# A change to a kernel

A Trainium2 kernel in Tile for eight cores. Each change is traced through the code before it is run; then its result is given, and at the end why.

## The inputs

From the reference program:

~~~python
kernel_name = 'mk_sandwich_d1_jaxref_r8_be3f50'
~~~

The reference program's inputs, by name, type and shape, before any split over the cores:

~~~text
L0_attn_x: bfloat16 [8, 1024, 128]
L0_attn_Wq: bfloat16 [512, 128]
L0_attn_Wk: bfloat16 [512, 128]
L0_attn_Wv: bfloat16 [512, 128]
L0_attn_Wo: bfloat16 [128, 512]
L0_ffn_router_prob: bfloat16 [4, 256, 4]
L0_ffn_norm_w: bfloat16 [128]
L0_ffn_norm_b: bfloat16 [128]
L0_ffn_q_w: bfloat16 [128, 128]
L0_ffn_q_b: bfloat16 [128]
L0_ffn_k_w: bfloat16 [128, 128]
L0_ffn_k_b: bfloat16 [128]
L0_ffn_v_w: bfloat16 [128, 128]
L0_ffn_v_b: bfloat16 [128]
L0_ffn_o_w: bfloat16 [128, 128]
L0_ffn_o_b: bfloat16 [128]
~~~

## The kernel

This version passes the check below. Parts that the changes do not touch are left out, as marked.

~~~python
import numpy as np
import ml_dtypes
from concourse import mybir
import concourse.bass as bass
from concourse.replica_groups import get_cc_xor_peer_info
F32 = mybir.dt.float32
BF = mybir.dt.bfloat16
ALU = mybir.AluOpType
ACTF = mybir.ActivationFunctionType
# ... lines 10 to 15 stand in the diff
C_END = C_CENTER + 512
def _consts():
    ident = np.eye(128, dtype=np.float32)
    perm = np.zeros((128, 128), np.float32)
    for j in range(128):
        perm[j ^ 8, j] = 1.0
    place = np.zeros((2, 128, 128), np.float32)
    for g in range(2):
        for h in range(4):
            for r in range(16):
                place[g, 64 * g + 16 * h + r, 32 * h + r] = 1.0
    hmask = np.zeros((128, 4), np.float32)
    for h in range(4):
        hmask[32 * h:32 * h + 32, h] = 1.0
    tri = np.zeros((128, 2, 64), np.float32)
    for a in range(2):
        for p in range(64):
            tri[: min(128, 2 * p + a + 1), a, p] = 1.0
    center = np.zeros((128, 4, 128), np.float32)
    for e in range(4):
        m = 128 >> e
        center[:m, e, :] = -1.0 / 128.0
        center[:m, e, :m] += np.eye(m)
    mats = np.concatenate([ident, perm, place[0], place[1], hmask, tri.reshape(128, 128),
                           center.reshape(128, 512)], axis=1)
    small = np.zeros((128, 8), np.float32)
    for e in range(4):
        small[: 128 >> e, e] = 1.0
    for h in range(4):
        small[32 * h + 16, 4] = 1.0
    small[:, 5] = -0.5
    d = np.arange(128) % 32
    inv = 1.0 / 10000.0 ** (2.0 * d / 64.0)
    ang = inv[:, None] * np.arange(1024)[None, :]
    sign = np.where((np.arange(128) % 64) < 32, -1.0, 1.0)[:, None]
    cos = np.cos(ang).reshape(128, 4, 1, 256)
# ... lines 52 to 58 stand in the diff
        self.ops, self.tile = [], None
    def alloc(self):
        self.tile = self.pool.tile(self.shape, self.dt, name=self.kind, tag=self.kind, bufs=self.bufs)
    def __getitem__(self, k):
        return self.tile[k]
class _Op:
    def __init__(self, engs, fn, ready, anchor, name):
        self.engs, self.fn, self.ready, self.anchor, self.name = engs, fn, ready, anchor, name
        self.preds, self.succs, self.bufs = {}, {}, []
        self.end = self.eng = None
UNITS = [(0, 0), (0, 1), (0, 2), (0, 3), (1, 0), (1, 1), (1, 2), (1, 3), (2, 0), (3, 0), (2, 1), (3, 1), (2, 2), (3, 2), (2, 3), (3, 3)]
ALL2 = [("2", e, g, [j]) for j in range(0, 8) for e, g in ((0, 0), (0, 1), (1, 0))]
ALL2 += [("2", 2, 0, [j, j + 1]) for j in (0, 2, 4, 6)]
ALL2 += [("2", 3, 0, [0, 1, 2, 3]), ("2", 3, 0, [4, 5, 6, 7])]
# ... lines 73 to 78 stand in the diff
class _Graph:
    def __init__(self):
        self.ops, self.writer, self.readers = [], {}, {}
    def op(self, engs, fn, r=(), w=(), ready=0.0, anchor=None, name=""):
        o = _Op(engs, fn, ready, anchor, name)
        for k in list(r) + list(w):
            b = k[0] if isinstance(k, tuple) else k
            if isinstance(b, _Buf) and b not in o.bufs:
                o.bufs.append(b)
                b.ops.append(o)
        for k in r:
            if k in self.writer:
                o.preds[self.writer[k]] = 1
            self.readers.setdefault(k, {})[o] = 1
        for k in w:
            if k in self.writer:
                o.preds[self.writer[k]] = 1
            o.preds.update(self.readers.get(k, {}))
            self.writer[k] = o
            self.readers[k] = {}
        o.preds.pop(o, None)
        for p in o.preds:
            p.succs[o] = 1
        self.ops.append(o)
        return o
    def schedule(self, horizon):
        ops = self.ops
        for o in reversed(ops):
            c = min(o.engs.values())
            lst = (o.anchor if o.anchor is not None else horizon) - (0.0 if o.anchor is not None else c)
# ... lines 109 to 111 left out
        free = {"P": 0.0, "A": 0.0, "V": 0.0, "G": 0.0, "D": 0.0}
        allocs = {}
        todo = list(ops)
# ... lines 115 to 118 left out
        while avail:
            best = {}
            for o in avail:
                slot = 0.0
                for b in o.bufs:
                    prev = allocs.setdefault(b.kind, [])
                    if b not in prev and len(prev) >= b.bufs:
                        slot = max([slot] + [99e9 if x.end is None else x.end + LAT[x.eng] for x in prev[-b.bufs].ops])
# ... lines 127 to 129 left out
                for e, c in o.engs.items():
                    t = max(o.ready, slot, free[e])
                    for p in o.preds:
                        t = max(t, p.end + (SELF[e] if p.eng == e else LAT[p.eng]))
                    if opt is None or t + c + BIAS[e] < opt[0] + opt[2] + BIAS[opt[1]]:
                        opt = (t, e, c)
                best.setdefault(opt[1], []).append((opt[0], o.lst, opt[2], o))
            assert best, [o.name or hex(id(o)) for o in avail]
            pick = None
            for e, cand in best.items():
                t0 = min(x[0] for x in cand)
                x = min((x for x in cand if x[0] <= t0 + 0.1), key=lambda x: (x[1], x[0]))
                if pick is None or x[0] < pick[1][0]:
                    pick = (e, x)
            e, (t, _, c, o) = pick
            o.eng, o.start, o.end = e, t, t + c
            free[e] = o.end
            o.new = [b for b in o.bufs if b not in allocs[b.kind]]
            for b in o.new:
                allocs[b.kind].append(b)
            order.append(o)
            avail.remove(o)
            for s in o.succs:
                npred[s] -= 1
                if not npred[s]:
                    avail.append(s)
        assert len(order) == len(ops), [o.name for o in ops if o.end is None][:20]
        return order
def kernel(tc, ins, outs):
# ... lines 159 to 184 stand in the diff
    ENG = {"A": A, "V": V, "G": G, "P": T, "D": SP}
    nosync = mybir.DependencyInfo(mybir.DependencyClass.NoSync, mybir.DependencyReason.DATA)
    graph = _Graph()
    op = graph.op
    def mm(shape, dt=F32):
        return _Buf("mm", ps_mm, 2, shape, dt)
    def wk(kind, shape, dt, bufs):
        return _Buf(kind, wp, bufs, shape, dt)
    def cA(n):
        return 0.05 + n * 0.000833
    def cV(n, rate=1, ptr=False):
        return (n / rate + (125 if ptr else 65)) / 960.0
    def cP(*ns):
        return sum(max(0.03, n / 2000.0) for n in ns)
    def copy(eng, o, i):
        if eng is A:
            A.copy(o, i)
        else:
            eng.tensor_copy(out=o, in_=i)
    def affine(eng, o, i, scale, bias):
        if eng is A:
            A.activation(o, i, ACTF.Identity, bias=bias, scale=1.0 if scale is None else scale)
        elif scale is None:
            eng.tensor_scalar(out=o, in0=i, scalar1=bias, scalar2=None, op0=ALU.add)
        else:
            eng.tensor_scalar(out=o, in0=i, scalar1=scale, scalar2=bias, op0=ALU.mult, op1=ALU.add)
    x_sb = cp.tile([128, 4, 2, 128], BF, name="x_sb")
    x_v = ins["L0_attn_x"][0].rearrange("(c p t) e -> c p (t e)", p=128, t=2)
    mats = cp.tile([128, C_END], BF, name="mats")
    w_nat = {n: cp.tile([128, 4, 128], BF, name="nat_" + n) for n in ("Wq", "Wk", "Wv")}
    def load_w(eng, n):
        eng.dma_start(out=w_nat[n][:].rearrange("p t e -> p (t e)"),
                      in_=ins["L0_attn_" + n][:, :].rearrange("(p t) e -> p (t e)", t=4))
    rope = cp.tile([128, 4, 2, 256], BF, name="rope")
    rope_dv = rope_d[:, :].rearrange("p (c k t) -> p c k t", c=4, k=2)
    wo_nat = cp.tile([128, 512], BF, name="nat_Wo")
    small = cp.tile([128, 8], F32, name="small")
    f_nat = cp.tile([128, 4, 128], BF, name="f_nat")
    cols = cp.tile([128, 5], BF, name="cols")
    SP.dma_start(out=x_sb[:, 0].rearrange("p t e -> p (t e)"), in_=x_v[0])
    A.dma_start(out=mats[:, 0:256], in_=mats_d[:, 0:256])
    load_w(SP, "Wq")
    load_w(A, "Wk")
    SP.dma_start(out=rope[:, 0:1], in_=rope_dv[:, 0:1])
    load_w(A, "Wv")
    A.dma_start(out=small[:], in_=small_d[:, :])
    SP.dma_start(out=mats[:, 256:C_END], in_=mats_d[:, 256:C_END])
    SP.dma_start(out=x_sb[:, 1].rearrange("p t e -> p (t e)"), in_=x_v[1])
    SP.dma_start(out=rope[:, 1:4], in_=rope_dv[:, 1:4])
    for c in range(2, 4):
        SP.dma_start(out=x_sb[:, c].rearrange("p t e -> p (t e)"), in_=x_v[c])
    SP.dma_start(out=wo_nat[:], in_=ins["L0_attn_Wo"][:, :])
    for i, n in enumerate(("q", "k", "v", "o")):
        SP.dma_start(out=f_nat[:, i, :], in_=ins[f"L0_ffn_{n}_w"][:, :])
    with nc.allow_non_contiguous_dma(reason="tiny bias vectors"):
        for i, n in enumerate(("norm_w", "norm_b", "q_b", "v_b", "o_b")):
            SP.dma_start(out=cols[:, i:i + 1], in_=ins["L0_ffn_" + n][:].unsqueeze(1))
    R_X = [2.5, 5.5, 7.5, 8.0]
    R_ID, R_W, R_ROPE, R_LATE = 3.0, {"Wq": 3.3, "Wk": 3.7, "Wv": 4.5}, [4.0, 7.0, 7.0, 7.0], 12.0
    ident = mats[:, C_IDENT:C_IDENT + 128]
    perm = mats[:, C_PERM:C_PERM + 128]
    place = [mats[:, C_PLACE:C_PLACE + 128], mats[:, C_PLACE + 128:C_PLACE + 256]]
    hmask = mats[:, C_HMASK:C_HMASK + 4]
    tri = mats[:, C_TRI:C_TRI + 128]
    center = mats[:, C_CENTER:C_CENTER + 512]
    expo_t = cp.tile([128, 1], F32, name="expo")
    expo = expo_t[:]
    NQ = 6
    qbd = [cp.tile([128, 2, 256], BF, name=f"qbd{k}") for k in range(NQ)]
    zeros = cp.tile([128, 512], BF, name="zeros")
    vaug = cp.tile([128, 8, 8, 65], BF, name="vaug")
    v2aug = cp.tile([128, 8, 8, 17], BF, name="v2aug")
    kT = [cp.tile([128, 1024], BF, name=f"kT{p}") for p in range(4)]
    k2T = cp.tile([128, 2, 1024], BF, name="k2T")
    negA = [cp.tile([128, 2, 128], BF, name=f"negA{i}") for i in range(2)]
    attn2 = [cp.tile([128, 2, 128], BF, name=f"attn2_{e}") for e in range(4)]
    recs = cp.tile([128, 64 + 30], F32, name="recs")
    ptl = [cp.tile([128, 2, 512], BF, name=f"ptl{i}") for i in range(3)]
    acc2 = ps_a2.tile([128, 30, 17], F32, name="acc2")
    warm = cp.tile([128, 8], F32, name="warm")
    def zero(t, pat):
# ... lines 266 to 271 stand in the diff
    op({"A": 1.4}, lambda e: A.activation(warm[:], zeros[:, 0:8], ACTF.Exp), r=["zeros"])
    op({"G": 0.3}, lambda e: G.memset(vaug[:, :, :, 64:65], 1.0), w=[("v", j) for j in range(8)])
    for i in range(3):
        op({"G": 0.3}, lambda e, i=i: G.memset(ptl[i][:, 1].rearrange("p (b t) -> p b t", b=4)[:, :, 0:64], 0.0),
           w=[("ptl", i)])
    op({"G": 0.3}, lambda e: G.memset(v2aug[:, :, :, 16:17], 1.0), w=[("v2", j) for j in range(8)])
    for i in range(2):
        op({"G": 0.14}, zero(negA[i], "p a t -> p (a t)"), w=[("negA", i)])
    for e_ in range(1, 4):
        op({"G": 0.14}, zero(attn2[e_], "p a t -> p (a t)"), w=[("attn2", e_)])
    op({"P": 0.45}, lambda e: T.matmul(acc2[:].rearrange("p a d -> p (a d)"), lhsT=zeros[:, 0:128], rhs=zeros[:, 0:510],
                                       start=True, stop=False, skip_group_check=True), r=["zeros"], w=["acc2"])
    def stats(src_key, src_fn, tag, centered=False):
        st, mv = wk("st" + tag, [128, 2, 6], F32, 2), wk("mv" + tag, [128, 2, 2], F32, 4)
        for a in range(2):
            op({"V": cV(128)}, lambda e, a=a: V.bn_stats(out=st[:, a, :], in_=src_fn(a)), r=[src_key], w=[st] if a == 0 else [(st, 1)])
        for a in range(2):
            op({"V": 0.075}, lambda e, a=a: V.bn_aggr(out=mv[:, a, :], in_=st[:, a, :]),
               r=[st, (st, 1)], w=[mv] if a == 0 else [(mv, 1)])
        return mv
    def rsqrt(src, tag, s1, s2, bufs=4):
        va, r = wk("va" + tag, [128, 2], F32, 2), wk("r" + tag, [128, 2], F32, bufs)
        if s2 is None:
            op({"V": 0.07}, lambda e: V.tensor_scalar(out=va[:], in0=src[:, :, 1], scalar1=s1, scalar2=None, op0=ALU.add),
               r=[src, (src, 1)], w=[va])
        else:
            op({"V": 0.07}, lambda e: V.tensor_scalar(out=va[:], in0=src[:, :, 1], scalar1=s1, scalar2=s2,
                                                      op0=ALU.mult, op1=ALU.add), r=[src, (src, 1)], w=[va])
        op({"G": 0.66}, lambda e: G.tensor_tensor(out=r[:], in0=va[:], in1=expo.to_broadcast([128, 2]), op=ALU.pow),
           r=[va, "expo"], w=[r])
        return r
    xnT = [cp.tile([128, 256], BF, name=f"xnT{c}") for c in range(4)]
    wT = {}
    def ln(c):
        xc = x_sb[:, c]
        op({"D": 0.0}, lambda e: None, w=[("x", c)], ready=R_X[c] - 2.2)
        mv = stats(("x", c), lambda a: xc[:, a, :], "x")
        r = rsqrt(mv, "x", EPS, None)
        xn = wk("xn", [128, 2, 128], BF, 2)
        for a in range(2):
            op({"V": 0.22, "G": 0.77}, lambda e, a=a: e.tensor_scalar(out=xn[:, a, :], in0=xc[:, a, :], scalar1=mv[:, a, 0:1],
                                                           scalar2=r[:, a:a + 1], op0=ALU.subtract, op1=ALU.mult),
               r=[("x", c), mv, (mv, 1), r], w=[xn] if a == 0 else [(xn, 1)])
        pt = mm([128, 2, 128], BF)
        def tr(e):
            for a in range(2):
                T.transpose(pt[:, a, :], xn[:, a, :], ident)
        op({"P": cP(128, 128)}, tr, r=[xn, (xn, 1)], w=[pt], ready=R_ID)
        op({"A": cA(256), "V": cV(256)}, lambda e: copy(e, xnT[c][:].rearrange("e (p a) -> e a p", a=2), pt[:]),
           r=[pt], w=[("xnT", c)], name=f"xnT{c}")
    def wt(name, variants):
        pt = _Buf("s", ps_s, 2, [128, 2, 4, 128], BF)
        for i, (idm, sfx) in enumerate(variants):
            def tr(e, i=i, idm=idm):
                for t in range(4):
                    T.transpose(pt[:, i, t, :], w_nat[name][:, t, :], idm)
            op({"P": 4 * 0.1}, tr, w=[(pt, i)], ready=max(R_ID, R_W[name]))
            w = wT[name + sfx] = cp.tile([128, 512], BF, name="T_" + name + sfx)
            op({"A": cA(512), "V": cV(512)}, lambda e, i=i, w=w: copy(
# ... lines 331 to 333 left out
    def swap_group(c, pg):
        qs, qw = (wk(n, [128, GROUP, 2, 256], BF, 6 // GROUP) for n in ("qs", "qw"))
        for i in range(GROUP):
            pa = mm([128, 2, 256])
            sl = slice(128 * (GROUP * pg + i), 128 * (GROUP * pg + i) + 128)
# ... lines 339 to 349 left out
    def qk(c, p):
        sl = slice(128 * p, 128 * p + 128)
        ta, tb = (wk(n, [128, 2, 256], BF, 4) for n in ("ta", "tb"))
        if c < ROT:
            for k, (sfx, t) in enumerate((("", ta), ("R", tb))):
                pa = mm([128, 2, 256])
# ... lines 356 to 360 left out
                op({"V": cV(512)}, lambda e, pa=pa, t=t, k=k: V.tensor_tensor(
                    out=t[:], in0=pa[:], in1=rope[:, c, k:k + 1, :].to_broadcast([128, 2, 256]), op=ALU.mult),
                   r=[pa], w=[t], ready=R_ROPE[c], name=f"rope{c}{p}")
# ... lines 364 to 368 left out
                op({"V": cV(512, 2), "G": 1.24}, lambda e, src=src, t=t, k=k: e.tensor_tensor(
                    out=t[:], in0=src[:, i], in1=rope[:, c, k:k + 1, :].to_broadcast([128, 2, 256]), op=ALU.mult),
                   r=[src, (src, i)], w=[t], ready=R_ROPE[c], name=f"rope{c}{p}")
        op({"V": cV(256, 2), "G": 0.62}, lambda e: e.tensor_tensor(
            out=kT[p][:, 256 * c:256 * c + 256], in0=ta[:, 1, :], in1=tb[:, 1, :], op=ALU.add), r=[ta, tb],
           w=[("k", c, p)])
        for b in range(2):
            rs = slice(64 * b, 64 * b + 64)
            op({"V": cV(256, 2), "G": 0.62}, lambda e, b=b, rs=rs: e.tensor_tensor(
                out=qbd[qix[c, p]][rs, b, :], in0=ta[rs, 0, :], in1=tb[rs, 0, :], op=ALU.add),
               r=[ta, tb], w=[("q", qix[c, p])] if b == 0 else [("qh", qix[c, p])])
    def vproj(c):
        for a in range(2):
            pv = mm([128, 8, 64])
# ... lines 383 to 387 left out
    woT = cp.tile([128, 4, 128], BF, name="woT")
    fT = cp.tile([128, 5, 128], BF, name="fT")
    owT = cp.tile([128, 4, 128], BF, name="owT")
    qbias = cp.tile([128, 2], F32, name="qbias")
    colf = cp.tile([128, 5], F32, name="colf")
    wseg = cp.tile([128, 3, 4], F32, name="wseg")
    obB = cp.tile([128, 128], BF, name="obB")
    def late():
        op({"D": 0.0}, lambda e: None, w=["late"], ready=R_LATE - 2.2)
        pt = mm([128, 4, 128])
# ... lines 398 to 419 left out
        op({"V": 0.07}, lambda e: V.tensor_copy(out=qbias[:], in_=pb[:]), r=[pb], w=["qbias"])
        op({"V": 0.07}, lambda e: V.tensor_copy(out=colf[:], in_=cols[:]), r=["late"], w=["colf"])
        for i in range(3):
            k = (0, 1, 3)[i]
            op({"V": 0.12}, lambda e, i=i, k=k: V.tensor_scalar(out=wseg[:, i, :], in0=small[:, 0:4], scalar1=colf[:, k:k + 1],
                                                           scalar2=None, op0=ALU.mult), r=["colf"], w=[("wseg", i)])
        op({"V": 0.1, "G": 0.3}, lambda e: e.tensor_copy(out=obB[:], in_=cols[:, 4:5].to_broadcast([128, 128])),
           r=["late"], w=["obB"])
    nlast = [0]
    def step1(c, p, jj, anchor, acc):
# ... lines 430 to 444 left out
        if last:
# ... lines 446 to 456 left out
            op({"V": cV(256, 2), "G": 0.6}, lambda e: e.tensor_tensor(out=lo, in0=lo, in1=mk, op=ALU.mult),
               w=[("ptl", i)])
            op({"V": cV(256, 2), "G": 0.6}, lambda e: e.tensor_tensor(out=hi, in0=hi, in1=mk, op=ALU.mult),
               w=[("ptlh", i)])
            rd = [("ptl", i), ("ptlh", i)]
            pt = t
        else:
            pt = wk("pt", [128, 2, 512], BF, 8)
            op({"A": cA(1024)}, lambda e: A.activation(pt[:], s[:], ACTF.Exp, scale=0.125), r=[s], w=[pt], anchor=anchor)
            rd = [pt]
        def pvf(e):
            first = None
            for u in range(2):
                j = jj + u
                for b in range(2):
                    for a in range(2):
# ... lines 473 to 475 left out
                        if j == 0:
                            if first is None:
                                first = m_
                            else:
                                tc.add_manual_dep(m_.ins, first.ins.name, nosync, reason="bank clear first")
        op({"P": 0.3}, pvf, r=rd + [("v", jj), ("v", jj + 1), "a1"], w=[acc], name=f"pv{c}{p}{jj}")
    def fin(c, p, acc):
        rec = recs[:, 16 * c + 4 * p:16 * c + 4 * p + 4]
        at = wk("at", [128, 4, 64], BF, 16)
        op({"V": 0.1}, lambda e: V.reciprocal(out=rec, in_=acc[:, :, 64]), r=[acc], w=[("rec", c, p)])
        op({"V": cV(256)}, lambda e: V.tensor_tensor(out=at[:], in0=acc[:, :, 0:64],
                                                     in1=rec.unsqueeze(2).to_broadcast([128, 4, 64]), op=ALU.mult),
           r=[acc, ("rec", c, p)], w=[at, "a1"])
        pt = mm([128, 2, 128], BF)
# ... lines 490 to 493 left out
        aT = wk(f"aT{p}", [128, 2, 128], BF, 4)
        op({"A": cA(256), "V": cV(256, 2)}, lambda e: copy(e, aT[:], pt[:]), r=[pt], w=[aT])
        return aT
    x1k, tck = {}, {}
    k0bd = cp.tile([128, 2, 4, 64], BF, name="k0bd")
    q2bd = {}
    def post(c, aTs):
        po = mm([128, 2, 128])
# ... lines 502 to 506 left out
        mv = stats(po, lambda a: po[:, a, :], "o")
        r = rsqrt(mv, "o", EPS, None)
        x1 = x1k[c] = cp.tile([128, 2, 128], F32, name=f"x1_{c}")
        for a in range(2):
            op({"V": 0.263}, lambda e, a=a: V.scalar_tensor_tensor(
                out=x1[:, a, :], in0=po[:, a, :], scalar=r[:, a:a + 1], in1=x_sb[:, c, a, :], op0=ALU.mult, op1=ALU.add),
               r=[po, r, ("x", c)], w=[("x1", c, a)])
        op({"V": 0.0}, lambda e: None, r=[("x1", c, 0), ("x1", c, 1)], w=[("x1", c)])
        mt = stats(("x1", c), lambda a: x1[:, a, :], "t")
        rz = rsqrt(mt, "z", 1.0 + EPS, EPS * EPS)
        z = wk("z", [128, 2, 128], BF, 2)
        for a in range(2):
            op({"V": 0.256}, lambda e, a=a: e.tensor_scalar(out=z[:, a, :], in0=x1[:, a, :], scalar1=mt[:, a, 0:1],
                                                            scalar2=rz[:, a:a + 1], op0=ALU.subtract, op1=ALU.mult),
               r=[("x1", c), mt, (mt, 1), rz], w=[z] if a == 0 else [(z, 1)])
        pz = mm([128, 2, 128], BF)
# ... lines 523 to 526 left out
        zT = wk("zT", [128, 256], BF, 4)
# ... lines 528 to 533 left out
            op({"V": 0.256, "G": 0.77}, lambda e, a=a: e.tensor_scalar(
                out=tc_[:, a, :], in0=x1[:, a, :], scalar1=mt[:, a, 0:1], scalar2=rt[:, a:a + 1], op0=ALU.subtract,
                op1=ALU.mult), r=[("x1", c), mt, (mt, 1), rt], w=[("tc", c, a)])
        nh = 8 >> c
# ... lines 538 to 545 left out
        pv = mm([128, 2, 8, 16])
# ... lines 547 to 553 left out
        if c == 0:
            for g in range(2):
                op({"G": 0.6}, lambda e, g=g: G.tensor_tensor(
                    out=k0bd[:, g], in0=k2T[:, g, 0:64].unsqueeze(1).to_broadcast([128, 4, 64]),
                    in1=hmask.unsqueeze(2).to_broadcast([128, 4, 64]), op=ALU.mult), r=[("k2", 0)], w=[("k0bd", g)])
        for g in range((nh + 3) // 4):
            pq, qp = mm([128, 256]), wk("qp", [128, 256], BF, 5)
            op({"P": cP(256)}, lambda e, pq=pq, g=g: T.matmul(pq[:], lhsT=fT[:, g, :], rhs=zT[:], start=True, stop=True),
               r=[zT, "fT"], w=[pq])
            op({"A": cA(256), "V": cV(256, 1, True)}, lambda e, pq=pq, qp=qp, g=g: affine(
                e, qp[:], pq[:], None, qbias[:, g:g + 1]), r=[pq, "qbias"], w=[qp])
            mx = wk("mx", [128, 2, 4], F32, 5)
            s0 = mm([128, 2, 4, 64])
            def s0f(e, s0=s0, qp=qp, g=g):
                for a in range(2):
                    T.matmul(s0[:, a, 0:hh, :].rearrange("p h k -> p (h k)"), lhsT=qp[:, 128 * a:128 * a + 128],
                             rhs=k0bd[:, g, 0:hh, :].rearrange("p h k -> p (h k)"), start=True, stop=True)
            op({"P": cP(64 * hh, 64 * hh)}, s0f, r=[qp, ("k0bd", g)], w=[s0])
            op({"V": cV(128 * hh)}, lambda e, s0=s0, mx=mx: V.tensor_reduce(
                out=mx[:, :, 0:hh], in_=s0[:, :, 0:hh, :], axis=AX.X, op=ALU.max), r=[s0], w=[mx])
            na = negA[g]
            op({"V": 0.07}, lambda e, mx=mx, na=na: V.tensor_scalar(
                out=na[:].rearrange("p a (h r) -> p a h r", h=4)[:, :, 0:hh, 16], in0=mx[:, :, 0:hh],
                scalar1=-1.0, scalar2=-SHIFT_SLACK, op0=ALU.mult, op1=ALU.add), r=[mx], w=[("negA", g)])
            pq2 = mm([128, 256])
            def qf(e, pq2=pq2, g=g, na=na):
                T.matmul(pq2[:], lhsT=fT[:, g, :], rhs=zT[:], start=True, stop=False, skip_group_check=True)
                for a in range(2):
                    T.matmul(pq2[:, 128 * a:128 * a + 128], lhsT=na[:, a, :], rhs=ident, start=False, stop=(a == 1),
                             skip_group_check=True)
            op({"P": cP(256, 128, 128)}, qf, r=[zT, "fT", ("negA", g)], w=[pq2])
            qb = q2bd[c, g] = cp.tile([128, hh, 256], BF, name=f"q2bd{c}_{g}")
            op({"V": cV(256 * hh, 1, True)}, lambda e, pq2=pq2, qb=qb, g=g: V.scalar_tensor_tensor(
                out=qb[:], in0=pq2[:].unsqueeze(1).to_broadcast([128, hh, 256]), scalar=qbias[:, g:g + 1],
                in1=hmask[:, 0:hh].unsqueeze(2).to_broadcast([128, hh, 256]), op0=ALU.add, op1=ALU.mult),
               r=[pq2, "qbias"], w=[("q2", c, g)], name=f"q2bd{c}{g}")
    abase = [0, 16, 24, 28]
    def step2(e_, g, js, anchor):
        nh = 8 >> e_
        hh = min(nh, 4)
        w = hh * 256
        tot = w * len(js)
        s = _Buf("s", ps_s, 2, [128, 2, 512], F32)
        pt = wk("pt", [128, 2, 512], BF, 8)
        def qkf(e):
            qv = q2bd[e_, g][:].rearrange("p h t -> p (h t)")
            sv = s[:].rearrange("p u t -> p (u t)")
            for i, j in enumerate(js):
                for n0 in range(0, w, 512):
                    n1 = min(n0 + 512, w)
                    T.matmul(sv[:, i * w + n0:i * w + n1], lhsT=k2T[:, g, 128 * j:128 * j + 128], rhs=qv[:, n0:n1],
                             start=True, stop=True, skip_group_check=True)
        op({"P": tot / 2000.0}, qkf, r=[("q2", e_, g)] + [("k2", j // 2) for j in js[::2]], w=[s])
        op({"A": cA(tot)}, lambda e: A.activation(pt[:].rearrange("p u t -> p (u t)")[:, 0:tot],
                                                  s[:].rearrange("p u t -> p (u t)")[:, 0:tot], ACTF.Exp,
                                                  scale=128.0 ** -0.5), r=[s], w=[pt], anchor=anchor)
        def pvf(e):
            pv = pt[:].rearrange("p u t -> p (u t)")
            for i, j in enumerate(js):
                for h in range(hh):
                    for a in range(2):
                        o0 = i * w + 256 * h + 128 * a
                        T.matmul(acc2[:, abase[e_] + a * nh + 4 * g + h, :], lhsT=pv[:, o0:o0 + 128],
# ... lines 617 to 623 stand in the diff
        ac = acc2[:, abase[e_]:abase[e_] + n, :]
        rec = recs[:, 64 + abase[e_]:64 + abase[e_] + n]
        op({"V": 0.1}, lambda e: V.reciprocal(out=rec, in_=ac[:, :, 16]), r=["acc2"], w=[("acc2", e_)])
        op({"V": cV(16 * n)}, lambda e: V.tensor_tensor(
            out=attn2[e_][:, :, 0:16 * nh].rearrange("p a (h d) -> p a h d", h=nh),
            in0=ac[:, :, 0:16].rearrange("p (a h) d -> p a h d", a=2),
            in1=rec.rearrange("p (a h) -> p a h", a=2).unsqueeze(3).to_broadcast([128, 2, nh, 16]), op=ALU.mult),
           r=[("acc2", e_)], w=[("attn2", e_)])
        pt, aT = mm([128, 2, 128], BF), wk("a2T", [128, 2, 128], BF, 2)
        def tr(e):
            for a in range(2):
                T.transpose(pt[:, a, :], attn2[e_][:, a, :], ident)
        op({"P": cP(128, 128)}, tr, r=[("attn2", e_)], w=[pt])
        op({"A": cA(256), "V": cV(256, 1, True)}, lambda e: affine(e, aT[:], pt[:], None, wseg[:, 2, e_:e_ + 1]),
           r=[pt, ("wseg", 2)], w=[aT])
        po = mm([128, 2, 128])
        def of(e):
            for a in range(2):
                T.matmul(po[:, a, :], lhsT=obB[:], rhs=center[:, 128 * e_:128 * e_ + 128], start=True, stop=False)
                T.matmul(po[:, a, :], lhsT=aT[:, a, :], rhs=owT[:, e_, :], start=False, stop=True)
        op({"P": cP(128) * 4}, of, r=[aT, "obB", "owT"], w=[po])
        gt = wk("gt", [128, 2, 128], F32, 2)
        op({"V": cV(256)}, lambda e: V.tensor_tensor(out=gt[:], in0=po[:], in1=tck[e_][:], op=ALU.add),
           r=[po, ("tc", e_, 0), ("tc", e_, 1)], w=[gt])
        sq, va, r = wk("sqg", [128, 2], F32, 4), wk("vag", [128, 2], F32, 4), wk("rg", [128, 2], F32, 4)
        def sumsq(e, a):
            junk = wp.tile([128, 128], F32, name="junk")
            if e is A:
                A.activation(junk[:], gt[:, a, :], ACTF.Square, accum_out=sq[:, a:a + 1])
            else:
                V.scalar_tensor_tensor(out=junk[:], in0=gt[:, a, :], scalar=1.0, in1=gt[:, a, :], op0=ALU.mult,
                                       op1=ALU.mult, accum_out=sq[:, a:a + 1])
        for a in range(2):
            op({"V": 0.21, "A": 0.3}, lambda e, a=a: sumsq(e, a), r=[gt], w=[(sq, a)])
        op({"V": 0.07}, lambda e: V.tensor_scalar(out=va[:], in0=sq[:], scalar1=1.0 / 128.0, scalar2=EPS, op0=ALU.mult,
                                                  op1=ALU.add), r=[(sq, 0), (sq, 1)], w=[va])
        op({"G": 0.66}, lambda e: G.tensor_tensor(out=r[:], in0=va[:], in1=expo.to_broadcast([128, 2]), op=ALU.pow),
           r=[va, "expo"], w=[r])
        for a in range(2):
# ... lines 663 to 684 stand in the diff
    plan, queue, wait = [], [], []
    for i, (c, p) in enumerate(UNITS):
        for jj in range(0, 2 * c + 2, 2):
            plan.append(("1", c, p, jj))
            for k in list(wait):
                wait.remove(k)
                if k[0] > 1:
                    wait.append((k[0] - 1, k[1]))
                else:
                    d = k[1]
                    queue += [q for q in ALL2 if max(q[1], q[3][-1] // 2) == d]
            if RATE[c] and len(plan) % RATE[c] == 0 and len(queue) > RESERVE:
                plan.append(queue.pop(0))
        if all((c, p_) in UNITS[:i + 1] for p_ in range(4)):
            wait.append((LAG, c))
# ... lines 700 to 712 left out
                step2(q[1], q[2], q[3], when[repr(q)])
    for c, p in UNITS:
        if c and c not in seen:
            ln(c)
        qk(c, p)
        if not seen:
            wt("Wv", ((ident, ""),))
        if c not in seen:
            vproj(c)
        seen.add(c)
        acc = _Buf("a1", ps_a1, 1, [128, 4, 65], F32)
        for jj in range(0, 2 * c + 2, 2):
            step1(c, p, jj, when[repr(("1", c, p, jj))], acc)
        aTs[c, p] = fin(c, p, acc)
        if (c, p) == UNITS[2]:
# ... lines 728 to 736 stand in the diff
~~~

## The check

Each version is built for the chip and then run in the instruction-level simulator with its race detector on. The run must end, and the outputs must be finite and agree with the reference within bounds. A version can fail by a data race, a semaphore race, a deadlock, NaN or inf, wrong values, a read of memory that it has not written, or a refusal by the build. The simulator fills memory that was never written with NaN and refuses most reads of bytes that still belong to an earlier tile. Tile gives a tile its slot at its first write; tiles of one tag take their slots in the order in which the code first writes them, while other ready work may be reordered; a deadlock over slots is found when the kernel is built.

## Change 1, to the kernel above

~~~diff
--- before.py
+++ after.py
@@ -10,6 +10,7 @@
 AX = mybir.AxisListType
 EPS = 1e-5
 SHIFT_SLACK = 60.0 * 128.0 ** 0.5
+DEN_MIN, DEN_MAX = 1e-30, 1e30
 def input_shard_spec():
     return {"L0_attn_x": (("core_a", "core_b", "hbm"), None, None)}
 C_IDENT, C_PERM, C_PLACE, C_HMASK, C_TRI, C_CENTER = 0, 128, 256, 512, 516, 644
@@ -52,7 +53,11 @@
     sin = (np.sin(ang) * sign).reshape(128, 4, 1, 256)
     rope = np.concatenate([cos, sin], axis=2)
     bf = ml_dtypes.bfloat16
-    return mats.astype(bf), small.astype(np.float32), rope.astype(bf)
+    mask = np.zeros((128, 2, 256), np.float32)
+    for a in range(2):
+        for p in range(128):
+            mask[p, a, 2 * p + a + 1:] = -1e30
+    return mats.astype(bf), small.astype(np.float32), rope.astype(bf), mask.reshape(128, 512).astype(bf)
 class _Buf:
     def __init__(self, kind, pool, bufs, shape, dt):
         self.kind, self.pool, self.bufs, self.shape, self.dt = kind, pool, bufs, shape, dt
@@ -73,6 +78,7 @@
 LAG, RESERVE, RATE, T0, DT = 12, 8, (0, 6, 4, 3), 12.0, 0.8
 ROT = 1
 GROUP = 2
+XSEND = 62.0
 LAT = {"P": 0.22, "A": 0.2, "V": 0.16, "G": 0.14, "D": 1.9}
 BIAS = {"P": 0.0, "A": 0.3, "V": 0.6, "G": 0.0, "D": 0.0}
 SELF = {"P": 0.0, "A": 0.06, "V": 0.07, "G": 0.07, "D": 0.0}
@@ -159,26 +165,34 @@
     nc = tc.nc
     out = outs[0]
     PS = bass.MemoryType.PSUM
-    mats_np, small_np, rope_np = _consts()
+    mats_np, small_np, rope_np, mask_np = _consts()
     mats_d = nc.inline_tensor(mats_np, "k_mats")
     small_d = nc.inline_tensor(small_np, "k_small")
     rope_d = nc.inline_tensor(rope_np.reshape(128, 2048), "k_rope")
+    mask_d = nc.inline_tensor(mask_np, "k_mask")
     with (
         tc.tile_pool(name="const", bufs=1) as cp,
-        tc.tile_pool(name="work", bufs=2) as wp,
         tc.tile_pool(name="ps_s", bufs=2, space=PS) as ps_s,
         tc.tile_pool(name="ps_mm", bufs=2, space=PS) as ps_mm,
         tc.tile_pool(name="ps_a1", bufs=1, space=PS) as ps_a1,
         tc.tile_pool(name="ps_a2", bufs=1, space=PS) as ps_a2,
     ):
-        every = [cp.tile([128, 8, 256], BF, name=f"every{e}") for e in range(4)]
+        every = [cp.tile([128, 8, 258 if e == 3 else 256], BF, name=f"every{e}") for e in range(4)]
+        xall = cp.tile([128, 8, 1024], BF, name="xall")
+        bad = cp.tile([1, 1], mybir.dt.int32, name="bad")
         with (
-            tc.collective(replica_groups=[list(range(8))], shared_outs=[t[:] for t in every], sems=4) as cc,
+            tc.tile_pool(name="work", bufs=2) as wp,
+            tc.collective(replica_groups=[list(range(8))], shared_outs=[t[:] for t in every] + [xall[:]], sems=5) as cc,
             tc.manual_schedule(engines={mybir.EngineType.PE, mybir.EngineType.Activation, mybir.EngineType.DVE,
                                         mybir.EngineType.Pool}),
         ):
-            _program(tc, ins, out, (mats_d, small_d, rope_d), cp, wp, ps_s, ps_mm, ps_a1, ps_a2, every, cc)
-def _program(tc, ins, out, consts, cp, wp, ps_s, ps_mm, ps_a1, ps_a2, every, cc):
+            kept = _program(tc, ins, out, (mats_d, small_d, rope_d), cp, wp, ps_s, ps_mm, ps_a1, ps_a2, every, xall, bad,
+                            cc)
+        flag = nc.values_load(bad[0:1, 0:1], min_val=0, max_val=1)
+        with tc.If(flag > 0, preferred_fallthrough_block=False):
+            with tc.tile_pool(name="slow", bufs=1) as sp:
+                _true_max(tc, out, mask_d, sp, ps_s, ps_mm, xall, kept)
+def _program(tc, ins, out, consts, cp, wp, ps_s, ps_mm, ps_a1, ps_a2, every, xall, bad, cc):
     nc = tc.nc
     mats_d, small_d, rope_d = consts
     V, A, G, T, SP = nc.vector, nc.scalar, nc.gpsimd, nc.tensor, nc.sync
@@ -266,6 +280,9 @@
         return lambda e: e.memset(t[:].rearrange(pat).bitcast(F32), 0.0)
     qix = {(c, p): (4 * p + c) % NQ for c in range(4) for p in range(4)}
     op({"G": 0.1}, lambda e: G.memset(expo, -0.5), w=["expo"])
+    ones = cp.tile([128, 1], F32, name="ones")
+    op({"G": 0.1}, lambda e: G.memset(ones[:], 1.0), w=["ones"])
+    op({"G": 0.1}, lambda e: G.memset(bad[:], 0), w=["bad"])
     op({"V": 0.3}, zero(zeros, "p t -> p t"), w=["zeros"])
     for i in range(NQ):
         op({"V": 0.3, "G": 0.25}, zero(qbd[i], "p b t -> p (b t)"), w=[("q", i), ("qh", i)])
@@ -617,7 +634,7 @@
                                  rhs=v2aug[:, j, 4 * g + h, :], start=False, stop=(j == 7), skip_group_check=True)
         op({"P": 0.026 * tot / 128}, pvf, r=[pt, "acc2"] + [("v2", j) for j in js] + [("acc2", e_)])
     out_v = out[:, :, :].rearrange("r (c p a) e -> c p r (a e)", p=128, a=2)
-    stg = [cp.tile([128, 256], BF, name=f"stg{e}") for e in range(4)]
+    stg = [cp.tile([128, 258 if e == 3 else 256], BF, name=f"stg{e}") for e in range(4)]
     def seg(e_):
         nh = 8 >> e_
         n = 2 * nh
@@ -663,22 +680,46 @@
             op({"V": 0.263}, lambda e, a=a: V.scalar_tensor_tensor(
                 out=stg[e_][:, 128 * a:128 * a + 128], in0=gt[:, a, :], scalar=r[:, a:a + 1], in1=x1k[e_][:, a, :],
                 op0=ALU.mult, op1=ALU.add), r=[gt, r, ("x1", e_)], w=[("stg", e_, a)])
-        def send(e):
-            for arm in tc.SwitchCoreId([mybir.EngineType.Pool, mybir.EngineType.SP], n=512):
-                r = arm.logical % 8
-                to = get_cc_xor_peer_info(arm.logical, r, node_id_4=arm.node_id_4) if r else None
-                cc.remote_dma(
-                    every[e_][:, r, :], stg[e_][:], remote_sem=cc.sems[e_],
-                    pid=to.peer_pid if r else arm.pa.pnc, routing_id=to.peer_routing_id if r else arm.pa.rid,
-                    dma_engine_mask=to.peer_dma_mask if r else 0xFFFF)
-                if r == 0:
-                    total = 16
-                    for q in range(1, 8):
-                        mask = get_cc_xor_peer_info(arm.logical + q, q, node_id_4=arm.node_id_4).peer_dma_mask
-                        total += bin(mask).count("1")
-                    cc.wait_inc(cc.sems[e_], total, acquire=[every[e_][:]])
-                    SP.dma_start(out=out_v[e_], in_=every[e_][:])
-        op({"G": 0.7}, send, r=[("stg", e_, 0), ("stg", e_, 1)], w=["bc"], anchor=t + 4.0 + 1.5 * e_)
+        op({"G": 0.7}, lambda e: sends(e_, every[e_], stg[e_][:]),
+           r=[("stg", e_, 0), ("stg", e_, 1)] + (["flag"] if e_ == 3 else []), w=["bc"], anchor=t + 4.0 + 1.5 * e_)
+    def arrivals(arm):
+        total = 16
+        for q in range(1, 8):
+            mask = get_cc_xor_peer_info(arm.logical + q, q, node_id_4=arm.node_id_4).peer_dma_mask
+            total += bin(mask).count("1")
+        return total
+    def sends(k, dst, src):
+        for arm in tc.SwitchCoreId([mybir.EngineType.Pool, mybir.EngineType.SP], n=512):
+            r = arm.logical % 8
+            to = get_cc_xor_peer_info(arm.logical, r, node_id_4=arm.node_id_4) if r else None
+            cc.remote_dma(
+                dst[:, r, :], src, remote_sem=cc.sems[k],
+                pid=to.peer_pid if r else arm.pa.pnc, routing_id=to.peer_routing_id if r else arm.pa.rid,
+                dma_engine_mask=to.peer_dma_mask if r else 0xFFFF)
+            if r == 0 and k < 4:
+                cc.wait_inc(cc.sems[k], arrivals(arm), acquire=[dst[:]])
+                SP.dma_start(out=out_v[k], in_=dst[:, :, 0:256])
+                if k == 3:
+                    low = cp.tile([1, 4], F32, name="low")
+                    src_, n = dst[0:1, :, 256], 4
+                    while n:
+                        G.tensor_tensor(out=low[:, 0:n], in0=src_[:, 0:n], in1=src_[:, n:2 * n], op=ALU.mult)
+                        src_, n = low, n // 2
+                    G.tensor_scalar(out=bad[:], in0=low[:, 0:1], scalar1=1.0, scalar2=None, op0=ALU.is_lt)
+                    cc.wait_inc(cc.sems[4], arrivals(arm), acquire=[xall[:]])
+    def check():
+        ind, cnt = cp.tile([128, 94], F32, name="ind"), cp.tile([128, 1], F32, name="cnt")
+        rd = [("rec", c, p) for c in range(4) for p in range(4)] + [("acc2", e_) for e_ in range(4)]
+        op({"G": 0.25, "V": 0.16}, lambda e: e.tensor_scalar(out=ind[:], in0=recs[:], scalar1=1.0 / DEN_MAX, scalar2=None,
+                                                             op0=ALU.is_ge), r=rd, w=["ind"])
+        op({"V": 0.17}, lambda e: V.scalar_tensor_tensor(out=ind[:], in0=recs[:], scalar=1.0 / DEN_MIN, in1=ind[:],
+                                                         op0=ALU.is_le, op1=ALU.mult, accum_out=cnt[:]),
+           r=rd + ["ind"], w=["cnt"])
+        pc = mm([1, 1])
+        op({"P": 0.1}, lambda e: T.matmul(pc[:], lhsT=cnt[:], rhs=ones[:], start=True, stop=True), r=["cnt", "ones"], w=[pc])
+        op({"V": 0.07}, lambda e: V.tensor_scalar(out=stg[3][0:1, 256:257], in0=pc[:], scalar1=128.0 * 94.0, scalar2=None,
+                                                  op0=ALU.is_equal), r=[pc, "flag0"], w=["flag"])
+    op({"G": 0.1}, lambda e: G.memset(stg[3][:, 256:258], 0.0), w=["flag0"])
     ln(0)
     wt("Wq", ((ident, ""), (perm, "R")))
     wt("Wk", ((ident, ""), (perm, "R")))
@@ -728,9 +769,170 @@
             late()
         if all((c, p_) in aTs for p_ in range(4)):
             stage2(c)
+    op({"G": 1.3}, lambda e: sends(4, xall, x_sb[:].rearrange("p c t e -> p (c t e)")),
+       r=[("x", c) for c in range(4)], w=["bc"], ready=XSEND, name="xsend")
     for e_ in range(4):
+        if e_ == 3:
+            check()
         seg(e_)
     for o in graph.schedule(t + 12.0):
         for b in o.new:
             b.alloc()
         o.fn(ENG[o.eng])
+    return dict(x=x_sb, rope=rope, ident=ident, hmask=hmask, center=center, small=small, expo=expo, wT=wT, woT=woT, fT=fT,
+                owT=owT, qbias=qbias, wseg=wseg, obB=obB, v=vaug, k2=k2T,
+                x1=[x1k[c] for c in range(4)], res=[tck[c] for c in range(4)])
+def _true_max(tc, out, mask_d, sp, ps_s, ps_mm, xall, k):
+    nc = tc.nc
+    V, A, G, T = nc.vector, nc.scalar, nc.gpsimd, nc.tensor
+    ident = k["ident"]
+    def sb(name, shape, dt=BF, bufs=1):
+        return sp.tile(shape, dt, name=name, tag=name, bufs=bufs)
+    def mm(shape, dt=F32):
+        return ps_mm.tile(shape, dt, name="mm", tag="mm", bufs=2)
+    def moments(src):
+        st, mv = sb("st", [128, 6], F32, 4), sb("mv", [128, 2], F32, 4)
+        V.bn_stats(out=st[:], in_=src)
+        V.bn_aggr(out=mv[:], in_=st[:])
+        return mv
+    def rsqrt(var, s1, s2):
+        va, r = sb("va", [128, 1], F32, 4), sb("r", [128, 1], F32, 4)
+        V.tensor_scalar(out=va[:], in0=var, scalar1=s1, scalar2=s2, op0=ALU.mult, op1=ALU.add)
+        G.tensor_tensor(out=r[:], in0=va[:], in1=k["expo"], op=ALU.pow)
+        return r
+    def probs(s, n, scale):
+        mx, den, rec = (sb(x, [128, 1], F32, 4) for x in ("mx", "den", "rec"))
+        V.tensor_reduce(out=mx[:], in_=s[:, 0:n], axis=AX.X, op=ALU.max)
+        V.tensor_scalar(out=mx[:], in0=mx[:], scalar1=-scale, scalar2=None, op0=ALU.mult)
+        p, pT = sb("p", [128, 1024], BF, 2), sb("pT", [128, 8, 128], BF, 2)
+        A.activation(p[:, 0:n], s[:, 0:n], ACTF.Exp, bias=mx[:], scale=scale, accum_out=den[:])
+        V.reciprocal(out=rec[:], in_=den[:])
+        pt = mm([128, 8, 128], BF)
+        for j in range(n // 128):
+            T.transpose(pt[:, j, :], p[:, 128 * j:128 * j + 128], ident)
+        V.tensor_copy(out=pT[:, 0:n // 128, :], in_=pt[:, 0:n // 128, :])
+        return pT, rec
+    def scores():
+        s = ps_s.tile([128, 2, 512], F32, name="s", tag="s", bufs=2)
+        return s[:].rearrange("p u t -> p (u t)")
+    mask = sb("mask", [128, 2, 256])
+    nc.sync.dma_start(out=mask[:].rearrange("p a t -> p (a t)"), in_=mask_d[:, :])
+    with tc.For_i(0, 8, 1) as b:
+        x = sb("x", [128, 4, 2, 128])
+        V.tensor_copy(out=x[:].rearrange("p c t e -> p (c t e)"), in_=xall[:, bass.ds(b, 1), :].rearrange("p o f -> p (o f)"))
+        xnT = sb("xnT", [128, 4, 256])
+        v = k["v"]
+        for c in range(4):
+            pt = mm([128, 2, 128], BF)
+            for a in range(2):
+                mv = moments(x[:, c, a, :])
+                r = rsqrt(mv[:, 1:2], 1.0, EPS)
+                xn = sb("xn", [128, 128], BF, 2)
+                V.tensor_scalar(out=xn[:], in0=x[:, c, a, :], scalar1=mv[:, 0:1], scalar2=r[:], op0=ALU.subtract, op1=ALU.mult)
+                T.transpose(pt[:, a, :], xn[:], ident)
+            V.tensor_copy(out=xnT[:, c, :].rearrange("e (p a) -> e a p", a=2), in_=pt[:])
+            for a in range(2):
+                pv = mm([128, 512])
+                T.matmul(pv[:], lhsT=xnT[:, c, 128 * a:128 * a + 128], rhs=k["wT"]["Wv"][:], start=True, stop=True)
+                A.copy(v[:, 2 * c + a, :, 0:64], pv[:].rearrange("p (h d) -> p h d", h=8))
+        at = sb("at", [128, 8, 512])
+        for p in range(4):
+            qkT = sb("qkT", [128, 2, 1024], BF, 2)
+            sl = slice(128 * p, 128 * p + 128)
+            for c in range(4):
+                rot = []
+                for i, sfx in enumerate(("", "R")):
+                    pa, t = mm([128, 2, 256]), sb("t" + sfx, [128, 2, 256], F32, 2)
+                    for u, n in enumerate(("Wq", "Wk")):
+                        T.matmul(pa[:, u, :], lhsT=k["wT"][n + sfx][:, sl], rhs=xnT[:, c, :], start=True, stop=True)
+                    V.tensor_tensor(out=t[:], in0=pa[:], in1=k["rope"][:, c, i:i + 1, :].to_broadcast([128, 2, 256]),
+                                    op=ALU.mult)
+                    rot.append(t)
+                V.tensor_tensor(out=qkT[:, :, 256 * c:256 * c + 256], in0=rot[0][:], in1=rot[1][:], op=ALU.add)
+            for h in range(2):
+                rs = slice(64 * h, 64 * h + 64)
+                for c in range(4):
+                    n = 256 * c + 256
+                    for a in range(2):
+                        s = scores()
+                        qv = qkT[rs, 0, 256 * c:256 * c + 256].rearrange("d (p a) -> d a p", a=2)[:, a, :]
+                        for n0 in range(0, n, 512):
+                            n1 = min(n, n0 + 512)
+                            T.matmul(s[:, n0:n1], lhsT=qv, rhs=qkT[rs, 1, n0:n1], start=True, stop=True)
+                        V.tensor_tensor(out=s[:, n - 256:n], in0=s[:, n - 256:n], in1=mask[:, a, :], op=ALU.add)
+                        pT, rec = probs(s, n, 0.125)
+                        po, h0 = mm([128, 64]), 128 * p + 64 * h
+                        for j in range(n // 128):
+                            T.matmul(po[:], lhsT=pT[:, j, :], rhs=v[:, j, 2 * p + h, 0:64], start=(j == 0), stop=(j == n // 128 - 1))
+                        V.tensor_scalar(out=at[:, 2 * c + a, h0:h0 + 64], in0=po[:], scalar1=rec[:], scalar2=None, op0=ALU.mult)
+        x1, res = k["x1"], k["res"]
+        q2, k2, v2 = sb("q2", [128, 2, 1024]), k["k2"], sb("v2", [128, 8, 128])
+        for c in range(4):
+            zT = sb("zT", [128, 256], BF, 2)
+            for a in range(2):
+                t = 2 * c + a
+                pt, aT = mm([128, 4, 128], BF), sb("aT", [128, 4, 128], BF, 2)
+                for p in range(4):
+                    T.transpose(pt[:, p, :], at[:, t, 128 * p:128 * p + 128], ident)
+                V.tensor_copy(out=aT[:], in_=pt[:])
+                po = mm([128, 128])
+                for p in range(4):
+                    T.matmul(po[:], lhsT=aT[:, p, :], rhs=k["woT"][:, p, :], start=(p == 0), stop=(p == 3))
+                mv = moments(po[:])
+                r = rsqrt(mv[:, 1:2], 1.0, EPS)
+                V.scalar_tensor_tensor(out=x1[t // 2][:, t % 2, :], in0=po[:], scalar=r[:], in1=x[:, c, a, :], op0=ALU.mult, op1=ALU.add)
+                mv = moments(x1[t // 2][:, t % 2, :])
+                r, rz = rsqrt(mv[:, 1:2], 1.0, EPS), rsqrt(mv[:, 1:2], 1.0 + EPS, EPS * EPS)
+                z = sb("z", [128, 128], BF, 2)
+                V.tensor_scalar(out=z[:], in0=x1[t // 2][:, t % 2, :], scalar1=mv[:, 0:1], scalar2=rz[:], op0=ALU.subtract, op1=ALU.mult)
+                V.tensor_scalar(out=res[t // 2][:, t % 2, :], in0=x1[t // 2][:, t % 2, :], scalar1=mv[:, 0:1], scalar2=r[:], op0=ALU.subtract,
+                                op1=ALU.mult)
+                pz = mm([128, 128], BF)
+                T.transpose(pz[:], z[:], ident)
+                V.tensor_scalar(out=zT[:, 128 * a:128 * a + 128], in0=pz[:], scalar1=k["wseg"][:, 0, c:c + 1],
+                                scalar2=k["wseg"][:, 1, c:c + 1], op0=ALU.mult, op1=ALU.add)
+                pv = mm([128, 128])
+                T.matmul(pv[:], lhsT=zT[:, 128 * a:128 * a + 128], rhs=k["fT"][:, 4, :], start=True, stop=True)
+                A.copy(v2[:, t, :], pv[:])
+            for g in range(2):
+                for dst, w, bias in ((q2, g, k["qbias"][:, g:g + 1]), (k2, 2 + g, None)):
+                    pq, cols = mm([128, 256]), slice(256 * c, 256 * c + 256)
+                    T.matmul(pq[:], lhsT=k["fT"][:, w, :], rhs=zT[:], start=True, stop=True)
+                    if bias is None:
+                        A.copy(dst[:, g, cols], pq[:])
+                    else:
+                        A.activation(dst[:, g, cols], pq[:], ACTF.Identity, bias=bias, scale=1.0)
+        y = sb("y", [128, 4, 2, 128])
+        for e in range(4):
+            nh = 8 >> e
+            for a in range(2):
+                t = 2 * e + a
+                at2 = sb("at2", [128, 128], BF, 2)
+                V.memset(at2[:], 0.0)
+                for h in range(nh):
+                    g, qm = h // 4, sb("qm", [128, 128], BF, 2)
+                    V.tensor_tensor(out=qm[:], in0=q2[:, g, 128 * t:128 * t + 128],
+                                    in1=k["hmask"][:, h % 4:h % 4 + 1].to_broadcast([128, 128]), op=ALU.mult)
+                    s = scores()
+                    for u in range(2):
+                        T.matmul(s[:, 512 * u:512 * u + 512], lhsT=qm[:], rhs=k2[:, g, 512 * u:512 * u + 512], start=True,
+                                 stop=True)
+                    pT, rec = probs(s, 1024, 128.0 ** -0.5)
+                    po = mm([128, 16])
+                    for j in range(8):
+                        T.matmul(po[:], lhsT=pT[:, j, :], rhs=v2[:, j, 16 * h:16 * h + 16], start=(j == 0), stop=(j == 7))
+                    V.tensor_scalar(out=at2[:, 16 * h:16 * h + 16], in0=po[:], scalar1=rec[:], scalar2=None, op0=ALU.mult)
+                pt, aT = mm([128, 128], BF), sb("a2T", [128, 128], BF, 2)
+                T.transpose(pt[:], at2[:], ident)
+                V.tensor_scalar(out=aT[:], in0=pt[:], scalar1=k["wseg"][:, 2, e:e + 1], scalar2=None, op0=ALU.add)
+                po = mm([128, 128])
+                T.matmul(po[:], lhsT=k["obB"][:], rhs=k["center"][:, 128 * e:128 * e + 128], start=True, stop=False)
+                T.matmul(po[:], lhsT=aT[:], rhs=k["owT"][:, e, :], start=False, stop=True)
+                gt, sq, junk = sb("gt", [128, 128], F32, 2), sb("sq", [128, 1], F32, 2), sb("junk", [128, 128], F32)
+                V.tensor_tensor(out=gt[:], in0=po[:], in1=res[t // 2][:, t % 2, :], op=ALU.add)
+                V.scalar_tensor_tensor(out=junk[:], in0=gt[:], scalar=1.0, in1=gt[:], op0=ALU.mult, op1=ALU.mult,
+                                       accum_out=sq[:])
+                r = rsqrt(sq[:], 1.0 / 128.0, EPS)
+                V.scalar_tensor_tensor(out=y[:, e, a, :], in0=gt[:], scalar=r[:], in1=x1[t // 2][:, t % 2, :], op0=ALU.mult, op1=ALU.add)
+        nc.sync.dma_start(out=out[bass.ds(b, 1), :, :].rearrange("r (c p a) e -> p (r c) (a e)", p=128, a=2),
+                          in_=y[:].rearrange("p c a e -> p c (a e)"))
~~~

### Trace

1. The diff in order.
 - `DEN_MIN, DEN_MAX` are added. `_consts` returns a fourth array, a [128, 512] bf16 mask. `XSEND` is added.
 - `kernel`: `work` moves into the inner `with`. `every[3]` grows to 258 columns, and `xall` [128,8,1024] BF and `bad` [1,1] int32 are new. `sems` goes from 4 to 5. After the inner block come `values_load`, `tc.If` and a `slow` pool.
 - `_program`: memsets of `ones` and `bad`; `stg[3]` grows to 258 columns.
 - `send` becomes `sends(k, dst, src)` plus `arrivals`. Core r == 0 multiplies eight flags through `low` and waits on `sems[4]`.
 - `check()`: `ind`, `cnt`, `pc` (tag `mm`) and `stg[3][0:1, 256:257]`, with keys `ind`, `cnt`, `flag0`, `flag`.
 - The tail: an `xsend` op, `check()` called when `e_ == 3`, and a returned dict. `_true_max` is new.

2. PSUM and space. `s` is [128,2,512] F32, 4 KiB or two banks, times 2 = 4 banks. `mm` takes 2, `a1` (4·65·4 = 1040 B) takes 1, and `acc2` (30·17·4 = 2040 B) takes 1, for 8 of 8. `pc` and the slow path reuse tags `mm` and `s`. The largest new `mm` tile is [128,8,128] BF = 2048 B, one bank. In SBUF `xall` adds 16 KiB. `slow` opens after `work` has closed. The full total cannot be formed from the printed lines.

3. Widths in the sends. `every[3][:, r, :]` is [128,258] and `stg[3][:]` is [128,258], so they match. The store reads `dst[:, :, 0:256]`, [128,8,256], against `out_v[3]` of the same size. Are columns 256:258 of `stg[3]` written on all partitions? `G.memset(stg[3][:, 256:258], 0.0)` writes `flag0`, the flag op reads `flag0`, and the e_ == 3 send reads `flag`. That chain is whole.

4. Flag reduction on core 0. `src_ = dst[0:1, :, 256]` is [1,8]. With n = 4, `low[0:4] = f[0:4]*f[4:8]`; n = 2 gives `low[0:2]*low[2:4]`; n = 1 gives `low[0]*low[1]`; n = 0 ends the loop. Then `is_lt` 1.0 goes to `bad`. All operands are SBUF on GpSimd, partition 0. `acquire=[dst[:]]` stands before them. On the other cores `bad` keeps the memset 0.

5. Semaphores. `sems[4]` is the fifth of `sems=5`. `sends(4, ...)` increments it, and `cc.wait_inc(cc.sems[4], arrivals(arm), acquire=[xall[:]])` is its only wait, inside k == 3. `xsend` is created before the segment sends and all write `bc`, so every core issues its k = 4 send before its k = 3 send. The wait therefore follows a send that each core reaches without needing this wait on core 0 to be met, and `arrivals` counts as the former code did. No cycle appears.

6. Does `check()` read only written bytes? `ind` takes `in0=recs[:]`, all 94 columns. The writers are `fin`, at `16*c+4*p`, four wide: c=0,p=0 gives 0:4, c=1,p=2 gives 24:28, c=3,p=3 gives 60:64. Then `seg`, at `64 + abase[e_]`, n wide: e_=0 gives 64:80, e_=1 gives 80:88, e_=2 gives 88:92, e_=3 gives 92:94. No printed line sets `recs` otherwise. So columns 92:94 come solely from `seg(3)`'s `V.reciprocal(out=rec, in_=ac[:, :, 16])`.

7. Is that reciprocal ordered before `ind`? The tail is `if e_ == 3: check()` and then `seg(e_)`, so `check()` creates its ops before those of `seg(3)`. `rd` names `("acc2", 3)`. In `_Graph.op` a read adds an edge only under `if k in self.writer`. Who has written the key `("acc2", 3)` by then? `step2`'s `pvf` lists it under `r` and has no `w`; the initial matmul writes the plain string `"acc2"`. The reciprocal in `seg` carries `w=[("acc2", e_)]`, and for e_=3 it does not exist yet. So no edge is added, and `ind` is entered in `readers[("acc2", 3)]`.

8. What happens when `seg(3)` is built? Its reciprocal writes `("acc2", 3)`, and `o.preds.update(self.readers.get(k, {}))` makes `ind` and the `cnt` op predecessors of it. The order is thus fixed the wrong way: in every schedule both read `recs[:, 92:94]` before the reciprocal writes them. Tile, seeing that program order, protects the reads against the later write, not the reverse. `fin` (built earlier) and e_ = 0 to 2 do have writers before `check()`, so only these two columns suffer.

9. Could the read be harmless? The columns have no earlier writer, so the simulator holds NaN there on all 128 partitions. Were it let through, `is_ge` with NaN would not give 1, `cnt` would be 92 rather than 94, the total would miss `128.0 * 94.0 = 12032`, and the flag would be 0. The slow path would then be taken. But the read itself is of never-written memory, which the check counts as a failure.

10. Remaining places, briefly. `pc` [1,1] is one `mm` slot, and the sum of at most 94 per row is exact in fp32. In `_true_max`, `V.tensor_tensor` on `s` has one PSUM input and one SBUF input (`mask`), within the limit in the Trainium skill's "PSUM — Partial Sum Buffer" page of one PSUM tensor input for VectorE. The q/k matmuls take both operands from partitions `rs`. The output rearrange merges r (size 1) with c: 4·256·128 = 1024·128, so the strides fit. No earlier failure is seen there.

11. Weighing. The exchange, the widths, the banks and the semaphores close. The read of `recs[:, 92:94]` by `ind` does not: key order in the graph places it ahead of its only writer on every schedule. The forecast is a read of memory never written, met first at `ind`; NaN carried onward is the less likely label, since the comparisons turn it into 0.

Verdict before the run: it reads memory that it has not written, or goes out of bounds (chance of passing: 10 in 100).

### Result

The version read memory that it had not written, or went out of bounds.

~~~text
concourse.bass_interp.WorkerFailure: Worker process crashed during simulation: 1 (exit code 1), 2 (exit code 1), 3 (exit code 1), 4 (exit code 1), 5 (exit code 1), 6 (exit code 1), 7 (exit code 1), 8 (exit code 1)
Worker 1 raised RuntimeError: Attempt to read data for sbuf tensor recs_176 (id: 43) accessed memory that's partially uninitialized
(The other workers' errors are in this exception's `raised`, and on stderr.)
~~~

## Trying a fix

Steps 6 to 8 found it: the partially uninitialized `recs_176` is columns 92:94, read by `ind` before `seg(3)` writes them. `check()` must run after that reciprocal is created and before the send reads `flag`. The same slip: the last send writes `bad` without naming its memset.

~~~diff
--- before.py
+++ after.py
@@ -642,4 +642,6 @@
         rec = recs[:, 64 + abase[e_]:64 + abase[e_] + n]
         op({"V": 0.1}, lambda e: V.reciprocal(out=rec, in_=ac[:, :, 16]), r=["acc2"], w=[("acc2", e_)])
+        if e_ == 3:
+            check()
         op({"V": cV(16 * n)}, lambda e: V.tensor_tensor(
             out=attn2[e_][:, :, 0:16 * nh].rearrange("p a (h d) -> p a h d", h=nh),
@@ -682,5 +684,5 @@
                 op0=ALU.mult, op1=ALU.add), r=[gt, r, ("x1", e_)], w=[("stg", e_, a)])
         op({"G": 0.7}, lambda e: sends(e_, every[e_], stg[e_][:]),
-           r=[("stg", e_, 0), ("stg", e_, 1)] + (["flag"] if e_ == 3 else []), w=["bc"], anchor=t + 4.0 + 1.5 * e_)
+           r=[("stg", e_, 0), ("stg", e_, 1)] + (["flag", "bad"] if e_ == 3 else []), w=["bc"], anchor=t + 4.0 + 1.5 * e_)
     def arrivals(arm):
         total = 16
@@ -773,6 +775,4 @@
        r=[("x", c) for c in range(4)], w=["bc"], ready=XSEND, name="xsend")
     for e_ in range(4):
-        if e_ == 3:
-            check()
         seg(e_)
     for o in graph.schedule(t + 12.0):
~~~

With `check()` after the reciprocal of `seg(3)`, every key in `rd` has a writer, so `ind` and the `cnt` op follow all 94 columns, and the send still finds a writer for `flag`. No tile or count is added; only the order of `pc` among the `mm` slots can move. The remaining risk is a second fault in the flag reduction, the fifth semaphore or the branch, none of which the failed run is known to have reached. Chance of passing: 83 in 100.

The patched version passed the check.

The pass confirms that reading `recs` after the reciprocal of `seg(3)` ends the refusal; the patched version was not run on a chip. The move cures the fault and gives up no part of the change. The `bad` key was not tested alone, so its need is not proven. The try calls it "the same slip", but there the key was not listed at all, while `("acc2", 3)` was listed before it had a writer. The forecast says "only the order of `pc` among the `mm` slots can move"; the `bad` edge and the moved ops can also shift other ops in the schedule.

## Why change 1 failed

The rule is in `_Graph.op`: a read adds an edge only under `if k in self.writer`, and a later write takes the earlier readers as predecessors. A key thus orders a read behind a write only if the writer was created first. Before the change no printed line read all of `recs`; in `seg`, the reader of each slice is created after its reciprocal.

A chip would be harmed too: the flag would judge stale bytes instead of segment 3's denominators.

The trace in hindsight. Steps 6 to 8 decided it, and they hold. Steps 1 and 5 are loose: they treat `cc.wait_inc` as a wait at its line, but by default that call declares the count and holds core 0's later accesses to `xall`; step 5's finding of no cycle stands. The result settles step 9's doubt: the read itself is refused, before any comparison turns NaN into 0. The pass of the patched version shows no other failure that this check finds; it does not show that the branch into `_true_max` was taken.

To carry over. When an added op reads a buffer under a graph that takes dependencies from creation order, check for each listed key that its writer was created earlier; a key with no writer yet gives no edge and puts the later write behind the read.
